# A change to a kernel

A Trainium2 kernel in raw Bass. Each change is traced through the code before it is run; then its result is given, and at the end why.

## The inputs

From the reference program:

~~~python
kernel_name = 'mk_hybrid_d1_jaxref_r8_e373a1'
~~~

The reference program's inputs, by name, type and shape:

~~~text
L0_attn_a_x: float32 [2, 1024, 128]
L0_attn_a_W_q: float32 [128, 1024]
L0_attn_a_W_k: float32 [128, 1024]
L0_attn_a_W_v: float32 [128, 1024]
L0_attn_a_content_bias: float32 [16, 64]
L0_attn_a_relative_bias: float32 [16, 64]
L0_attn_a_W_rel: float32 [64, 64]
L0_attn_a_b_rel: float32 [64]
L0_attn_a_W_o: float32 [1024, 128]
L0_attn_a_b_o: float32 [128]
L0_attn_b_w_qkv: float32 [128, 384]
L0_attn_b_b_qkv: float32 [384]
L0_attn_b_w_out: float32 [128, 128]
L0_attn_b_b_out: float32 [128]
L0_ffn_W_r: float32 [128, 128]
L0_ffn_W_k: float32 [128, 128]
L0_ffn_W_v: float32 [128, 128]
L0_ffn_mu_r: float32 [128]
L0_ffn_mu_k: float32 [128]
~~~

## The kernel

This version passes the check below. Parts that the changes do not touch are left out, as marked.

~~~python
from contextlib import ExitStack
import numpy as np
import concourse.bass as bass
from concourse import mybir
P = 128
E = 128
NB, NT = 2, 1024
BLK = NT // P
H, D = 16, 64
NP_ = H // 2
CH = 512
CB = CH // P
NC = NB * NT // CH
HALVES = NT // CH
HALO = 16
SUB = 32
WIN = SUB + 2 * HALO
NW = CH // SUB
CK = CH + 2 * HALO
KH = CK // 2
SIDE = WIN
EDGE = HALO + SIDE
XC = CK + 2 * SIDE
NX = NW + 2
HB, DB = 16, 8
PARTS = 3
KROWS = PARTS * PARTS * DB
EPS = 1e-5
INF = 10000.0
SCALE = 1.0 / float(np.sqrt(np.float32(H * D)))
ALU = mybir.AluOpType
ACT = mybir.ActivationFunctionType
AX = mybir.AxisListType
# ... lines 34 to 44 left out
        for blk in range(CB):
# ... lines 46 to 60 left out
def layouts(i):
# ... lines 62 to 67 left out
    return {
# ... lines 69 to 75 left out
        "brel": np.tile(a["L0_attn_a_b_rel"], 2)[:, None],
# ... lines 77 to 82 left out
class NormSems:
    def __init__(self, sem, name):
        (self.st, self.mv, self.lnv, self.rstd, self.xh, self.t_ps, self.t_ev) = (
            sem(f"{name}_{n}") for n in ("st", "mv", "lnv", "rstd", "xh", "t_ps", "t_ev"))
class FfnSet:
    def __init__(self, sem, name, bank, xh, out, mix, prev, k, e, s, stats):
        self.bank, self.xh, self.out, self.mix, self.prev, self.k, self.e, self.s = bank, xh, out, mix, prev, k, e, s
        self.stat, self.mv, self.lnv, self.rstd = stats
        self.ln = NormSems(sem, name)
        (self.s_prev, self.s_mix, self.s_r_ps, self.s_k_ps, self.s_relu, self.s_sq, self.s_exp, self.s_one, self.s_sig,
         self.s_v_ps, self.s_gate, self.s_out) = (
            sem(f"{name}_{n}") for n in "prev mix r_ps k_ps relu sq exp one sig v_ps gate out".split())
def program(nc, ins, out_dram, split_dram, rq_dram):
    ctx = ExitStack()
    with ctx:
        def sb(name, shape, dt=F32):
            return ctx.enter_context(nc.sbuf_tensor(name, shape, dt))
        def sem(name):
            return ctx.enter_context(nc.semaphore(name))
        ps = ctx.enter_context(nc.psum_tensor("ps", [P, 8, 512], F32))
        x_tok = sb("x_tok", [P, NB * BLK, E])
        ident = sb("ident", [P, P])
# ... lines 105 to 113 left out
        wr_t = sb("wr_t_sb", [P, E])
        wk_t = sb("wk_t_sb", [P, E])
        wv2_t = sb("wv2_t_sb", [P, E])
# ... lines 117 to 160 left out
        x1 = sb("x1", [P, CB, E])
        xh = sb("xh", [P, CB, E])
        fx = sb("fx", [P, NB, NT + 1])
        x_mid = x_tok
        second = lambda lo, hi: arena[:, 12288 + lo * CH:12288 + hi * CH]
        pair_of = lambda v: v.rearrange("p (a t) -> p a t", a=2)
        blocks_of = lambda v: v.rearrange("p (k e) -> p k e", e=E)
        F = [FfnSet(sem, "f0", 5, xh[:], x1[:], sb("fmix", [P, 2, CH])[:], sb("fprev", [P, 2, CH])[:],
                    sb("fk", [P, CH])[:], sb("fe", [P, CH])[:], sb("fs", [P, CH])[:], (stat, mv, lnv, rstd)),
             FfnSet(sem, "f1", 1, blocks_of(second(0, 1)), blocks_of(second(1, 2)), pair_of(second(2, 4)),
                    pair_of(second(4, 6)), xT[:, 0, 0:CH], second(6, 7), second(7, 8),
                    (stat[:, CB:], mv[:, CB:], lnv[:, CB:], rstd[:, CB:]))]
        x3t = arena[:, 12288:12800]
# ... lines 174 to 193 left out
        lnb = NormSems(sem, "b")
        ln_end = [NormSems(sem, f"end{b}") for b in range(NB)]
        f_exp, f_relu, f_gate = F[0].s_exp, F[0].s_relu, F[0].s_gate
# ... lines 197 to 201 left out
        (wf_done, den_act, ln_done, r_act, r_free, item_ps, item_done, b_bias) = map(sem, names)
        out_stored = [sem(f"out_stored{k}") for k in range(NB)]
        stack_in, rqx_in, z_ev, g_done = ([sem(f"{n}{s}") for s in range(2)]
                                                  for n in ("stack_in", "rqx_in", "z_ev", "g_done"))
# ... lines 206 to 217 left out
        def zh_view(v, par):
            return zh[:, par::2, 2 * v * SUB:(2 * v + 2) * SUB].rearrange("p g (w t) -> p w g t", w=2)
        def ln_stats(d, f, q, n, src):
            d.memset(idle[:, 0:1], 0.0)
            for blk in range(CB):
                ins_ = d.bn_stats(f.stat[:, blk, :], src(blk))
            ins_.then_inc(q.st, 1)
            d.wait_ge(q.st, n + 1)
            d.memset(idle[:, 1:2], 0.0)
            for blk in range(CB):
                ins_ = d.bn_aggr(f.mv[:, blk, :], f.stat[:, blk, :])
            ins_.then_inc(q.mv, 1)
        def ln_apply(d, f, q, n, src):
            d.wait_ge(q.mv, n + 1)
            d.wait_ge(q.rstd, n + 1)
            for blk in range(CB):
                ins_ = d.tensor_scalar(f.xh[:, blk, :], src(blk), f.mv[:, blk, 0:1], f.rstd[:, blk:blk + 1], ALU.subtract, ALU.mult)
            ins_.then_inc(q.xh, 1)
        def ln_act(a, f, q, n):
            a.wait_ge(q.mv, n + 1)
            a.activation(f.lnv[:, 0:CB], f.mv[:, 0:CB, 1], ACT.Ln, bias=eps[:, 0:1]).then_inc(q.lnv, 1)
            a.wait_ge(q.lnv, n + 1)
            a.activation(f.rstd[:, 0:CB], f.lnv[:, 0:CB], ACT.Exp, scale=-0.5).then_inc(q.rstd, 1)
        def fx_at(b, hf, back=0):
            return fx[:, bass.ds(b, 1), bass.ds(hf * CH + 1 - back, CH)].rearrange("p a t -> p (a t)")
        def ffn_turn(t, f, n):
            t.wait_ge(f.ln.xh, n + 1)
            t.wait_ge(f.s_exp, n + START)
            for blk in range(CB):
                mm = t.transpose(ps[:, f.bank, blk * P:(blk + 1) * P], f.xh[:, blk, :], ident[:])
            mm.then_inc(f.ln.t_ps, 1)
        def ffn_key_gate(t, f, n):
            t.wait_ge(f.s_mix, n * 2 + 2)
            t.wait_ge(f.s_relu, n + START)
            t.matmul(ps[:, f.bank + 1, :], wk_t[:], f.mix[:, 1, :], start=True, stop=True).then_inc(f.s_k_ps, 1)
            t.wait_ge(f.ln.t_ev, n + 1)
            for blk in range(CB):
                mm = t.matmul(ps[:, f.bank, blk * P:(blk + 1) * P], f.mix[:, 0, blk * P:(blk + 1) * P], wr_t[:], start=True, stop=True)
            mm.then_inc(f.s_r_ps, 1)
        def ffn_value(t, f, n):
            t.wait_ge(f.s_sq, n + 1)
            t.wait_ge(f.s_gate, n + START)
            for blk in range(CB):
                mm = t.matmul(ps[:, f.bank + 2, blk * P:(blk + 1) * P], f.k[:, blk * P:(blk + 1) * P], wv2_t[:], start=True, stop=True)
            mm.then_inc(f.s_v_ps, 1)
        def ffn_turned(a, f, n, b, hf):
            a.wait_ge(f.ln.t_ps, n + 1)
            a.copy(fx_at(b, hf), ps[:, f.bank, :]).then_inc(f.ln.t_ev, 1)
        def relu_square(a, f, n):
            a.wait_ge(f.s_k_ps, n + 1)
            a.wait_ge(f.s_v_ps, n + START)
            a.activation(f.k, ps[:, f.bank + 1, :], ACT.Relu).then_inc(f.s_relu, 1)
            a.wait_ge(f.s_relu, n + 1 + START)
            a.activation(f.k, f.k, ACT.Square).then_inc(f.s_sq, 1)
        def ffn_act(a, f, n):
            relu_square(a, f, n)
            a.wait_ge(f.s_r_ps, n + 1)
            a.wait_ge(f.s_one, n + START)
            a.activation(f.e, ps[:, f.bank, :], ACT.Exp, scale=-1.0).then_inc(f.s_exp, 1)
        def ffn_mix(d, f, n, b, hf):
            d.wait_ge(f.ln.t_ev, n + 1)
            for k in (1, 0):
                d.tensor_scalar(f.prev[:, k, :], fx_at(b, hf, 1), mu_rest[:, k:k + 1], None, ALU.mult).then_inc(f.s_prev, 1)
            for m, k in enumerate((1, 0)):
                d.wait_ge(f.s_prev, n * 2 + m + 1)
                d.scalar_tensor_tensor(f.mix[:, k, :], fx_at(b, hf), mu[:, k:k + 1], f.prev[:, k, :], ALU.mult, ALU.add).then_inc(f.s_mix, 1)
        def ffn_sigmoid(d, f, n):
            d.wait_ge(f.s_exp, n + 1 + START)
            d.tensor_scalar(f.s, f.e, 1.0, None, ALU.add).then_inc(f.s_one, 1)
            d.wait_ge(f.s_one, n + 1 + START)
            d.reciprocal(f.s, f.s).then_inc(f.s_sig, 1)
        def ffn_gate(d, f, n, res, dst):
            d.wait_ge(f.s_sig, n + 1)
            d.wait_ge(f.s_v_ps, n + 1 + START)
            d.tensor_tensor(f.s, ps[:, f.bank + 2, :], f.s, ALU.mult).then_inc(f.s_gate, 1)
            d.wait_ge(f.s_gate, n + 1 + START)
            d.tensor_tensor(dst, f.s.rearrange("p (k e) -> p k e", e=E), res, ALU.add).then_inc(f.s_out, 1)
        QUARTERS = [(F[1 - b], hf + (NC if b == 1 else 0), b, hf) for b in range(NB) for hf in range(HALVES)]
        def in_order(text, **parts):
            for word in text.split():
                parts[word[:-1]](*QUARTERS[int(word[-1])])
        def end_stats(d, b):
            d.memset(idle[:, 0:1], 0.0)
            for blk in range(b * BLK, (b + 1) * BLK):
                ins_ = d.bn_stats(stat[:, blk, :], x_mid[:, blk, :])
            ins_.then_inc(ln_end[b].st, 1)
            d.wait_ge(ln_end[b].st, 1)
            for blk in range(b * BLK, (b + 1) * BLK):
                ins_ = d.bn_aggr(mv[:, blk, :], stat[:, blk, :])
            ins_.then_inc(ln_end[b].mv, 1)
# ... lines 308 to 313 left out
        WU_BANKS, WVO_BANKS = (6, 7, 0, 1), (2, 3, 6, 7)
        START, START_DMA = 1, 16
        RF = 5
        first = {
            "sp": (parts_stored, rq_stored, *out_stored),
            "pool": (rot_done, norm_done, b_rot, g_done[0], g_done[1]),
            "pe": (s_ps, pt_ps, pv_ps, y_ps, k_ps, b_qk_t, *(f.s_v_ps for f in F)),
            "act": (q_ev, k_ev, pt_ev, b_rqt, b_hi, b_exp, b_mid, exp_done, *(f.s_exp for f in F), *(f.s_relu for f in F)),
            "dve": (u_ev, x1_done, s_masked, b_qkv, b_elu, b_r1, b_lo, *(f.s_gate for f in F), *(f.s_one for f in F)),
# ... lines 323 to 328 left out
        NI = NB * NP_ // 2
        ACT_LIST = [0, 1, 2, 4, 5, 6, 8, 9, 10, 12, 13, 15, 14]
        NA = len(ACT_LIST)
        ITEMS = [("U", 0), ("U", 1), ("U", 2), ("U", 3), ("O", 0), ("U", 4), ("U", 5), ("O", 1), ("U", 6)]
        PER = len(ITEMS)
        def turn_no(i, s):
            return 2 * i + s
        def items_of(it):
            if isinstance(it, int) and it == 0:
                return [x for x in ITEMS if x[0] == "U"], 0
            return ITEMS, it * PER - 2
        def before(i, s):
            return (i, 0) if s else (i - 1, 1)
        def if_any(eng, s, n):
            if not isinstance(n, int) or n > 0:
                eng.wait_ge(s, n)
# ... lines 345 to 362 left out
        def behind(eng, s, per, c):
            if not isinstance(c, int):
                eng.wait_ge(s, (c - 1) * per + START)
# ... lines 366 to 520 left out
        def _(pe):
# ... lines 522 to 557 left out
            def pe_chunk(c, back):
# ... lines 559 to 586 left out
                def turn_probs(p):
                    t.wait_ge(norm_done, c * NP_ + p + 1 + START)
                    t.wait_ge(pt_ev, c * NP_ + p + START)
                    for blk in range(CB):
                        mm = t.transpose(ps[:, 7, blk * P:(blk + 1) * P], pr[:, p % 2, blk].rearrange("p h w -> p (h w)"), ident[:])
                    mm.then_inc(pt_ps, 1)
                def values_out(blk):
                    t.wait_ge(ze_ev, c * 8 + 2 * blk + 2)
                    t.wait_ge(zo_ev, c * 8 + 2 * blk + 2)
                    dst = ps[:, 4, blk * P:(blk + 1) * P]
                    for h in range(H):
                        t.matmul(dst, zh[:, h, blk * P:(blk + 1) * P], wvo[:, h, :], start=(h == 0), stop=False)
                    mm = t.matmul(dst, ones[:], bo[:], start=False, stop=True)
                    if blk == CB - 1:
                        mm.then_inc(y_ps, 1)
# ... lines 602 to 605 left out
                    for k in range(4 * k5, min(4 * k5 + 4, NX)):
                        mm = t.transpose(ps[:, bank, (k % 4) * P:(k % 4 + 1) * P], xc[:, k * SUB:k * SUB + P], ident[:])
                    mm.then_inc(xw_ps, 1)
                steps = pe_background(c - 1) if back else [nothing] * (NW // 2 + 2)
                t.wait_ge(xc_ready, c + 1)
                proj(0)
                behind(t, b_rqt, 1, c)
# ... lines 613 to 625 left out
                    if p >= 2:
                        turn_probs(p - 2)
                    scores(p)
                turn_probs(NP_ - 2)
                turn_probs(NP_ - 1)
                t.wait_ge(s_masked, c * NP_ + NP_ + START)
                t.wait_ge(pt_ev, c * NP_ + NP_ + START)
                t.wait_ge(q_ev, c * NP_ + NP_ + START)
                t.wait_ge(u_ev, c * NP_ + NP_ + START)
                t.wait_ge(k_ev, c * NP_ + NP_ + START)
                for v in range(NW // 2):
                    if v >= 2:
                        t.wait_ge(ze_ev, c * 8 + v - 1)
# ... lines 639 to 644 left out
                                          xw[rows, w + 2 * (1 - par), :], pt[rows, :, w * SUB:(w + 1) * SUB], start=True, stop=True)
                            if w2:
                                mm.then_inc(pv_ps, 1)
                    if v < NW // 2 - 1:
                        steps[v + 1]()
                    if v % 2 and v > 1:
                        values_out(v // 2 - 1)
                steps[NW // 2]()
                values_out(CB - 1)
                steps[NW // 2 + 1]()
            def pe_background(n):
                def turn_out():
                    t.wait_ge(b_rqt, n + START)
                    t.wait_ge(b_hi, 2 * n + START)
                    t.wait_ge(b_r1, 2 * n + START)
                    ffn_turn(t, F[0], n)
                def turn_mid():
                    t.wait_ge(lnb.xh, n + 1)
                    t.wait_ge(f_exp, n + 1 + START)
                    for blk in range(CB):
                        mm = t.transpose(ps[:, 5, blk * P:(blk + 1) * P], xh[:, blk, :], ident[:])
                    mm.then_inc(lnb.t_ps, 1)
                def project(side):
                    t.wait_ge((lnb.t_ev, f_relu, f_gate)[side], n + 1 + (START if side else 0))
                    for blk in range(CB):
                        mm = t.matmul(ps[:, 5 + side, blk * P:(blk + 1) * P], x3t[:, blk * P:(blk + 1) * P],
                                      wqkv[:, side * E:(side + 1) * E], start=True, stop=True)
                    mm.then_inc(b_qkv_ps, 1)
                def projections():
                    for side in range(3):
                        project(side)
                def turn_qk():
                    t.wait_ge(b_elu, n + 1 + START)
                    t.wait_ge(b_qkv, n * 3 + 3 + START)
                    for side in range(2):
                        for blk in range(CB):
                            mm = t.transpose(ps[:, 6 + side, blk * P:(blk + 1) * P], qkv[:, side, blk], ident[:])
                        mm.then_inc(b_qk_t, 1)
                def turn_rotated():
                    t.wait_ge(b_rot, n * 2 + 1 + START)
                    for blk in range(CB):
                        mm = t.transpose(ps[:, 5, blk * P:(blk + 1) * P], rq[:, blk, :], ident[:])
                    mm.then_inc(b_rq_t, 1)
                return [nothing, turn_out, lambda: ffn_key_gate(t, F[0], n), lambda: ffn_value(t, F[0], n), nothing,
                        turn_mid, projections, nothing, turn_qk, turn_rotated]
            def den(s, gi, ih, bank):
                h, jb = gi % 2, gi // 2
                return t.matmul(ps[:, bank, :], ks[0:KROWS, s, h, jb * P:(jb + 1) * P],
                                qs[0:KROWS, s, h, ih * 512:(ih + 1) * 512], start=True, stop=True)
            def den_a(i, s, n):
                no = turn_no(i, s) * NA + n
                bank = 2 * ((s * NA + n) % 2)
# ... lines 697 to 712 left out
            def item(i, s, k):
                items, base = items_of(turn_no(i, s))
                kind, j = items[k]
                bank = 4 + (s + k) % 2
                if_any(t, item_done, base + k - 1)
                if kind == "U":
                    mm = den(s, 4 * (j // 2) + 3, j % 2, bank)
                else:
                    mm = output(*before(i, s), j, bank)
                mm.then_inc(item_ps, 1)
            def z(i, s, jb, ih):
                it, m = turn_no(i, s), jb // 2
                t.wait_ge(r_act, it * NA + 3 * m + (2 if jb % 2 == 0 else 3 if m < 3 else 4))
                if jb % 2:
                    lst, base = items_of(it)
                    t.wait_ge(item_done, base + lst.index(("U", 2 * m + ih if m < 3 else 6)) + 1)
                for h in range(2):
                    mm = t.matmul(ps[D * h:D * (h + 1), 6 + ih, :], wf[:, s, h, jb].rearrange("p a d -> p (a d)"),
                                  r_buf[:, 4 * (m % 2) + 2 * (jb % 2) + h, ih * 512:(ih + 1) * 512],
                                  start=(jb == 0), stop=(jb == BLK - 1))
                return mm
            ORDER = ["u a a z z u a z z", "u u a a z z u a z z", "u a a z z u a z z a", "u a a z z u a z z"]
            def next_turn(i, s):
                return (i, 1) if s == 0 else (i + 1, 0)
            def turn_pe(i, s):
                it = turn_no(i, s)
                more = s == 0 or not isinstance(i, int) or i < NI - 1
                lst, _ = items_of(it)
                ahead_a = [(i, s, n) for n in range(3, NA)] + ([(*next_turn(i, s), n) for n in range(3)] if more else [])
                ahead_u = [(i, s, k) for k in range(2, len(lst))] + ([(*next_turn(i, s), k) for k in range(2)] if more else [])
                done, waited = 0, False
                for m in range(4):
                    for x in ORDER[m].split():
                        if x in ("a", "u"):
                            if not {"a": ahead_a, "u": ahead_u}[x]:
                                continue
                            which = {"a": ahead_a, "u": ahead_u}[x].pop(0)
                            if which[1] != s and not waited:
                                t.wait_ge(stack_in[which[1]], (which[0] + 1) * 192)
                                waited = True
                            {"a": den_a, "u": item}[x](*which)
                        elif x == "z":
                            if done == 0:
                                t.wait_ge(wf_done, it + 1)
                                pi, ps_ = before(i, s)
                                if_any(t, z_ev[ps_], pi + 1)
                            mm = z(i, s, done // 2, done % 2)
                            done += 1
                            if done % 4 == 0:
                                mm.then_inc(r_free, 1)
            def ahead():
                t.wait_ge(stack_in[0], 192)
                t.wait_ge(x1_done, NC + START)
                item(0, 0, 0)
                for n in range(3):
                    den_a(0, 0, n)
            chunks(t, pe_chunk, pe_background, ahead)
            t.wait_ge(b_rqt, NC + START)
            item(0, 0, 1)
            t.wait_ge(b_r1, 2 * NC + START)
            turns(t, turn_pe)
            parts_pe = dict(turn=lambda f, n, b, hf: ffn_turn(t, f, n), key=lambda f, n, b, hf: ffn_key_gate(t, f, n),
# ... lines 775 to 785 left out
        def _(act):
# ... lines 787 to 805 left out
            def act_chunk(c, back):
                def evac_proj(p):
                    a.wait_ge(q_ps, c * NP_ + p + 1)
                    a.wait_ge(s_ps, c * NP_ + max(p - 1, 0) + START)
                    a.activation(qt[0:D, p % 2, 0, :], ps[0:D, 0, :], ACT.Identity, bias=cb_pair[0:D, p:p + 1])
                    a.activation(qt[D:P, p % 2, 1, :], ps[D:P, 0, :], ACT.Identity, bias=cb_pair[D:P, p:p + 1]).then_inc(q_ev, 1)
                    a.wait_ge(k_ps, c * NP_ + p + 1 + START)
                    for par in range(2):
                        rows = slice(D * par, D * par + D)
                        ins_ = a.activation(kt[rows, p % 2, par, :].rearrange("p (a t) -> p a t", a=2), ps[rows, 3:5, 0:KH],
                                            ACT.Identity, bias=brel[rows, 0:1])
                    ins_.then_inc(k_ev, 1)
                def exp_s(p):
                    a.wait_ge(sub_done, c * NP_ + p + 1)
                    a.wait_ge(pt_ps, c * NP_ + max(p - 1, 0) + START)
                    a.activation(pr[:, p % 2], sm[:, p % 2], ACT.Exp, scale=SCALE).then_inc(exp_done, 1)
                def evac_probs(p):
                    a.wait_ge(pt_ps, c * NP_ + p + 1 + START)
                    a.copy(pt[:, p, :], ps[:, 7, :]).then_inc(pt_ev, 1)
                def evac_windows(k5):
                    a.wait_ge(xw_ps, c * 5 + k5 + 1)
                    if k5 == 0:
                        a.wait_ge(pv_ps, c * 16 + START)
                    n = min(4, NX - 4 * k5)
                    a.copy(xw[:, 4 * k5:4 * k5 + n, :], ps[:, 5 + k5 % 3, 0:n * E].rearrange("p (w e) -> p w e", w=n)).then_inc(xw_ev, 1)
                steps = act_background(c - 1) if back else [nothing] * (NW // 2 + 2)
                evac_proj(0)
                for k5 in range(3):
                    evac_windows(k5)
# ... lines 835 to 838 left out
                behind(a, b_qk_t, 2, c)
                behind(a, b_r1, 2, c)
                for p in range(NP_ + 1):
                    if p >= 1:
                        exp_s(p - 1)
                    if p > 0 and p + 1 < NP_:
                        evac_proj(p + 1)
                    if p >= 2:
                        evac_probs(p - 2)
                evac_probs(NP_ - 1)
                steps[0]()
                for v in range(NW // 2):
                    a.wait_ge(pv_ps, c * 16 + 2 * v + 1 + START)
                    a.wait_ge(y_ps, c + START)
                    a.copy(zh_view(v, 0), ps[:, 2 * (v % 2), :].rearrange("p (w g t) -> p w g t", w=2, g=NP_)).then_inc(ze_ev, 1)
                    steps[v + 1]()
                steps[NW // 2 + 1]()
            def act_background(n):
                b, hf = n // HALVES, n % HALVES
                def turned():
                    a.wait_ge(lnb.t_ps, n + 1)
                    a.copy(x3t, ps[:, 5, :]).then_inc(lnb.t_ev, 1)
                def exp_neg():
                    for side in range(2):
                        a.wait_ge(b_min, n * 2 + side + 1)
                        a.activation(qk_neg[:, side], qk_neg[:, side], ACT.Exp).then_inc(b_exp, 1)
                def split():
                    a.wait_ge(parts_stored, n * 32 + START_DMA)
                    for side in range(2):
                        a.wait_ge(b_qk_t, n * 2 + side + 1 + START)
                        a.copy(parts[:, side, 0, :], ps[:, 6 + side, :]).then_inc(b_hi, 1)
                    for side in range(2):
                        a.wait_ge(b_r1, n * 2 + side + 1 + START)
                        a.copy(parts[:, side, 1, :], rest[:, side, :]).then_inc(b_mid, 1)
                def rotated():
                    a.wait_ge(b_rq_t, n + 1)
                    a.copy(rqt, ps[:, 5, :]).then_inc(b_rqt, 1)
                def first():
                    a.wait_ge(rq_stored, n * 16 + START_DMA)
                    ffn_act(a, F[0], n)
                return [lambda: ln_act(a, F[0], F[0].ln, n), lambda: ffn_turned(a, F[0], n, b, hf), first, nothing,
                        lambda: ln_act(a, F[0], lnb, n), turned, exp_neg, nothing, split, rotated]
            def parts_of(s, n):
                k = (s * NA + n) % 2
                gi = ACT_LIST[n]
                r = r_buf[:, gi % 8, :]
                if gi == 15:
                    return ps[:, 2 * k, :], r[:, 512:1024]
                return ps[:, 2 * k:2 * k + 2, :].rearrange("p a t -> p (a t)"), r
            def log(i, s, n):
                no = turn_no(i, s) * NA + n
                src, dst = parts_of(s, n)
                a.wait_ge(den_act, no + 1)
                a.wait_ge(r_free, turn_no(i, s) * 4 + ACT_LIST[n] // 4 - 1 + RF)
                a.activation(dst, src, ACT.Ln).then_inc(ln_done, 1)
            def inv(i, s, n):
# ... lines 895 to 912 left out
            def ahead():
                log(0, 0, 0)
                for n in range(2):
                    log(0, 0, n + 1)
                    inv(0, 0, n)
# ... lines 918 to 921 left out
            def gate(f, n, b, hf):
                a.wait_ge(f.s_r_ps, n + 1)
                a.wait_ge(f.s_gate, n + START)
                a.activation(f.e, ps[:, f.bank, :], ACT.Sigmoid).then_inc(f.s_exp, 1)
            parts_act = dict(turned=lambda f, n, b, hf: ffn_turned(a, f, n, b, hf),
                             square=lambda f, n, b, hf: relu_square(a, f, n), gate=gate)
            in_order("turned0 square0", **parts_act)
            end_rstd(a, 1)
            a.wait_ge(rq_stored, NC * 16 + START_DMA)
            in_order("gate0 turned1 turned2 square1 gate1 square2 gate2 turned3 square3 gate3", **parts_act)
        @block.vector
        def _(dve):
# ... lines 934 to 967 left out
            def dve_chunk(c, back):
# ... lines 969 to 975 left out
                def mask_max(p):
                    d.wait_ge(s_ps, c * NP_ + p + 1 + START)
                    d.wait_ge(exp_done, c * NP_ + max(p - 1, 0) + START)
                    src = ps[:, 5 + p % 2, :].rearrange("p (k h w) -> p k h w", h=2, w=WIN)
                    for par in range(2):
                        ins_ = d.scalar_tensor_tensor(sm[:, p % 2, :, par, :], src[:, :, par, :], head_const[:, 2 * p + par:2 * p + par + 1],
                                                      mask[:, bass.ds(hf, 1)].rearrange("p a k w -> p (a k) w"), ALU.add, ALU.add)
                    ins_.then_inc(s_masked, 1)
                    d.wait_ge(s_masked, c * NP_ + p + 1 + START)
                    d.tensor_reduce(mx[:, p % 2, :], sm[:, p % 2].rearrange("p k h w -> p (k h) w"), AX.X, ALU.max).then_inc(mx_done, 1)
                def total(p):
                    d.wait_ge(exp_done, c * NP_ + p + 1 + START)
                    d.tensor_reduce(tot[:, p % 2, :], pr[:, p % 2].rearrange("p k h w -> p (k h) w"), AX.X, ALU.add).then_inc(sum_done, 1)
                    d.wait_ge(sum_done, c * NP_ + p + 1)
                    d.wait_ge(norm_done, c * NP_ + max(p - 1, 0) + START)
                    d.reciprocal(rtot[:, p % 2, :], tot[:, p % 2, :]).then_inc(rec_done, 1)
                steps = dve_background(c - 1) if back else [nothing] * (NW // 2 + 2)
                d.wait_ge(k_ps, c * NP_ + START)
                if back:
                    d.wait_ge(xw_ps, c * 5)
                d.tensor_copy(xc[:], xT[:, bass.ds(b, 1), bass.ds(hf * CH, XC)].rearrange("p a t -> p (a t)")).then_inc(xc_ready, 1)
                behind(d, b_exp, 2, c)
                behind(d, b_elu, 1, c)
# ... lines 999 to 1006 left out
                        total(p - 1)
                    if p < NP_:
                        mask_max(p)
                steps[0]()
                for v in range(NW // 2):
                    d.wait_ge(pv_ps, c * 16 + 2 * v + 2 + START)
                    d.wait_ge(y_ps, c + START)
                    d.tensor_copy(zh_view(v, 1), ps[:, 2 * (v % 2) + 1, :].rearrange("p (w g t) -> p w g t", w=2, g=NP_)).then_inc(zo_ev, 1)
                    steps[v + 1]()
                d.wait_ge(y_ps, c + 1 + START)
                d.tensor_tensor(x1[:], ps[:, 4, :].rearrange("p (k e) -> p k e", e=E), x_tok[:, bass.ds(c * CB, CB), :],
                                ALU.add).then_inc(x1_done, 1)
            def dve_background(n):
                b, hf = n // HALVES, n % HALVES
                x_c = x_mid[:, bass.ds(n * CB, CB), :]
                mid = lambda k: x_mid[:, bass.ds(n * CB + k, 1), :].rearrange("p a e -> p (a e)")
                bias = lambda side: bqkv[:, side * E:(side + 1) * E].unsqueeze(1).broadcast_to([P, CB, E])
                def norm_in():
                    d.wait_ge(x1_done, n + 1 + START)
                    ln_stats(d, F[0], F[0].ln, n, lambda k: x1[:, k, :])
                    ln_apply(d, F[0], F[0].ln, n, lambda k: x1[:, k, :])
                def mix():
                    d.wait_ge(b_rot, 2 * n + START)
                    ffn_mix(d, F[0], n, b, hf)
                def gate_norm():
                    ffn_gate(d, F[0], n, x1[:], x_c)
                    d.wait_ge(F[0].s_out, n + 1)
                    ln_stats(d, F[0], lnb, n, mid)
                    ln_apply(d, F[0], lnb, n, mid)
                    d.wait_ge(lnb.xh, n + 1)
                    d.tensor_tensor(x_c, x_c, bout[:].unsqueeze(1).broadcast_to([P, CB, E]), ALU.add).then_inc(b_bias, 1)
                def add_bias():
                    for side in range(3):
                        dst = qkv[:, side] if side < 2 else v_tok[:, bass.ds(n * CB, CB), :]
                        d.wait_ge(b_qkv_ps, n * 3 + side + 1)
                        d.tensor_tensor(dst, ps[:, 5 + side, :].rearrange("p (k e) -> p k e", e=E), bias(side), ALU.add).then_inc(b_qkv, 1)
                        if side < 2:
                            d.wait_ge(b_qkv, n * 3 + side + 1 + START)
                            d.tensor_scalar(qk_neg[:, side], qkv[:, side].rearrange("p k n -> p (k n)"), 0.0, None, ALU.min).then_inc(b_min, 1)
                def elu_one():
                    d.wait_ge(b_exp, n * 2 + 2 + START)
                    flat = qkv[:].rearrange("p a k n -> p (a k n)")
                    d.scalar_tensor_tensor(flat, flat, 0.0, qk_neg[:].rearrange("p a t -> p (a t)"), ALU.max, ALU.add).then_inc(b_elu, 1)
                def split():
                    for side in range(2):
                        d.wait_ge(b_hi, n * 2 + side + 1 + START)
                        d.tensor_tensor(rest[:, side, :], ps[:, 6 + side, :], parts[:, side, 0, :], ALU.subtract).then_inc(b_r1, 1)
                    for side in range(2):
                        d.wait_ge(b_mid, n * 2 + side + 1 + START)
                        d.wait_ge(b_r1, n * 2 + side + 1 + START)
                        d.tensor_tensor(parts[:, side, 2, :], rest[:, side, :], parts[:, side, 1, :], ALU.subtract).then_inc(b_lo, 1)
                return [norm_in, mix, nothing, lambda: ffn_sigmoid(d, F[0], n), gate_norm,
                        nothing, add_bias, elu_one, split, nothing]
            def take(i, s, k):
                it = turn_no(i, s)
                lst, base = items_of(it)
                kind, j = lst[k]
                bank = 4 + (s + k) % 2
                if kind == "U":
                    m = j // 2
                    d.wait_ge(r_free, it * 4 + m - 1 + RF)
                    d.wait_ge(item_ps, base + k + 1)
                    d.reciprocal(r_buf[:, (4 * m + 3) % 8, (j % 2) * 512:(j % 2 + 1) * 512], ps[:, bank, :]).then_inc(item_done, 1)
                else:
                    b = turn_no(*before(i, s)) // NP_
# ... lines 1072 to 1081 left out
            def norm(f, n, b, hf):
# ... lines 1083 to 1086 left out
                for blk in range(CB):
                    at = b * BLK + hf * CB + blk
                    ins_ = d.tensor_scalar(f.xh[:, blk, :], x_mid[:, at, :], mv[:, at, 0:1], rstd[:, at:at + 1], ALU.subtract, ALU.mult)
                ins_.then_inc(f.ln.xh, 1)
            def mix(f, n, b, hf):
                if hf:
                    d.wait_ge(f.s_r_ps, n)
                ffn_mix(d, f, n, b, hf)
            def gate(f, n, b, hf):
                d.wait_ge(f.s_exp, n + 1 + START)
                d.wait_ge(f.s_v_ps, n + 1 + START)
                if hf:
                    d.wait_ge(f.s_out, n)
                d.tensor_tensor(f.s, ps[:, f.bank + 2, :], f.e, ALU.mult).then_inc(f.s_gate, 1)
            total = NB * NP_ * PER - 2
            end_stats(d, 0)
            in_order("norm0 mix0", norm=norm, mix=mix)
# ... lines 1104 to 1113 left out
def kernel(**inputs):
# ... lines 1115 to 1120 left out
    ins = {k: nc.dram_tensor(f"in_{k}", v.shape, mybir.dt.from_np(v.dtype), kind="ExternalInput").ap() for k, v in arrays.items()}
    out = nc.dram_tensor("out", [NB * NT // CH, P, CB, E], F32, kind="ExternalOutput").ap()
    split = nc.dram_tensor("split_parts", [2, NB, PARTS, P, NT], BF16, kind="Internal").ap()
    rq = nc.dram_tensor("rotated_q", [NB, P, NT], F32, kind="Internal").ap()
# ... lines 1125 to 1129 left out
~~~

## The check

Each version is built for the chip and then run in the instruction-level simulator with its race detector on. The run must end, and the outputs must be finite and agree with the reference within bounds. A version can fail by a data race, a semaphore race, a deadlock, NaN or inf, wrong values, a read of memory that it has not written, or a refusal by the build. The simulator fills memory that was never written with NaN and refuses most reads of bytes that still belong to an earlier tile.

## Change 1, to the kernel above

~~~diff
--- before.py
+++ after.py
@@ -85,8 +85,9 @@
         (self.st, self.mv, self.lnv, self.rstd, self.xh, self.t_ps, self.t_ev) = (
             sem(f"{name}_{n}") for n in ("st", "mv", "lnv", "rstd", "xh", "t_ps", "t_ev"))
 class FfnSet:
-    def __init__(self, sem, name, bank, xh, out, mix, prev, k, e, s, stats):
-        self.bank, self.xh, self.out, self.mix, self.prev, self.k, self.e, self.s = bank, xh, out, mix, prev, k, e, s
+    def __init__(self, sem, name, banks, xh, out, mix, prev, k, e, s, stats):
+        self.gate_bank, self.key_bank, self.value_bank = banks
+        self.xh, self.out, self.mix, self.prev, self.k, self.e, self.s = xh, out, mix, prev, k, e, s
         self.stat, self.mv, self.lnv, self.rstd = stats
         self.ln = NormSems(sem, name)
         (self.s_prev, self.s_mix, self.s_r_ps, self.s_k_ps, self.s_relu, self.s_sq, self.s_exp, self.s_one, self.s_sig,
@@ -165,9 +166,9 @@
         second = lambda lo, hi: arena[:, 12288 + lo * CH:12288 + hi * CH]
         pair_of = lambda v: v.rearrange("p (a t) -> p a t", a=2)
         blocks_of = lambda v: v.rearrange("p (k e) -> p k e", e=E)
-        F = [FfnSet(sem, "f0", 5, xh[:], x1[:], sb("fmix", [P, 2, CH])[:], sb("fprev", [P, 2, CH])[:],
+        F = [FfnSet(sem, "f0", (0, 1, 4), xh[:], x1[:], sb("fmix", [P, 2, CH])[:], sb("fprev", [P, 2, CH])[:],
                     sb("fk", [P, CH])[:], sb("fe", [P, CH])[:], sb("fs", [P, CH])[:], (stat, mv, lnv, rstd)),
-             FfnSet(sem, "f1", 1, blocks_of(second(0, 1)), blocks_of(second(1, 2)), pair_of(second(2, 4)),
+             FfnSet(sem, "f1", (2, 3, 5), blocks_of(second(0, 1)), blocks_of(second(1, 2)), pair_of(second(2, 4)),
                     pair_of(second(4, 6)), xT[:, 0, 0:CH], second(6, 7), second(7, 8),
                     (stat[:, CB:], mv[:, CB:], lnv[:, CB:], rstd[:, CB:]))]
         x3t = arena[:, 12288:12800]
@@ -244,36 +245,36 @@
             t.wait_ge(f.ln.xh, n + 1)
             t.wait_ge(f.s_exp, n + START)
             for blk in range(CB):
-                mm = t.transpose(ps[:, f.bank, blk * P:(blk + 1) * P], f.xh[:, blk, :], ident[:])
+                mm = t.transpose(ps[:, f.gate_bank, blk * P:(blk + 1) * P], f.xh[:, blk, :], ident[:])
             mm.then_inc(f.ln.t_ps, 1)
         def ffn_key_gate(t, f, n):
             t.wait_ge(f.s_mix, n * 2 + 2)
             t.wait_ge(f.s_relu, n + START)
-            t.matmul(ps[:, f.bank + 1, :], wk_t[:], f.mix[:, 1, :], start=True, stop=True).then_inc(f.s_k_ps, 1)
+            t.matmul(ps[:, f.key_bank, :], wk_t[:], f.mix[:, 1, :], start=True, stop=True).then_inc(f.s_k_ps, 1)
             t.wait_ge(f.ln.t_ev, n + 1)
             for blk in range(CB):
-                mm = t.matmul(ps[:, f.bank, blk * P:(blk + 1) * P], f.mix[:, 0, blk * P:(blk + 1) * P], wr_t[:], start=True, stop=True)
+                mm = t.matmul(ps[:, f.gate_bank, blk * P:(blk + 1) * P], f.mix[:, 0, blk * P:(blk + 1) * P], wr_t[:], start=True, stop=True)
             mm.then_inc(f.s_r_ps, 1)
         def ffn_value(t, f, n):
             t.wait_ge(f.s_sq, n + 1)
             t.wait_ge(f.s_gate, n + START)
             for blk in range(CB):
-                mm = t.matmul(ps[:, f.bank + 2, blk * P:(blk + 1) * P], f.k[:, blk * P:(blk + 1) * P], wv2_t[:], start=True, stop=True)
+                mm = t.matmul(ps[:, f.value_bank, blk * P:(blk + 1) * P], f.k[:, blk * P:(blk + 1) * P], wv2_t[:], start=True, stop=True)
             mm.then_inc(f.s_v_ps, 1)
         def ffn_turned(a, f, n, b, hf):
             a.wait_ge(f.ln.t_ps, n + 1)
-            a.copy(fx_at(b, hf), ps[:, f.bank, :]).then_inc(f.ln.t_ev, 1)
+            a.copy(fx_at(b, hf), ps[:, f.gate_bank, :]).then_inc(f.ln.t_ev, 1)
         def relu_square(a, f, n):
             a.wait_ge(f.s_k_ps, n + 1)
             a.wait_ge(f.s_v_ps, n + START)
-            a.activation(f.k, ps[:, f.bank + 1, :], ACT.Relu).then_inc(f.s_relu, 1)
+            a.activation(f.k, ps[:, f.key_bank, :], ACT.Relu).then_inc(f.s_relu, 1)
             a.wait_ge(f.s_relu, n + 1 + START)
             a.activation(f.k, f.k, ACT.Square).then_inc(f.s_sq, 1)
         def ffn_act(a, f, n):
             relu_square(a, f, n)
             a.wait_ge(f.s_r_ps, n + 1)
             a.wait_ge(f.s_one, n + START)
-            a.activation(f.e, ps[:, f.bank, :], ACT.Exp, scale=-1.0).then_inc(f.s_exp, 1)
+            a.activation(f.e, ps[:, f.gate_bank, :], ACT.Exp, scale=-1.0).then_inc(f.s_exp, 1)
         def ffn_mix(d, f, n, b, hf):
             d.wait_ge(f.ln.t_ev, n + 1)
             for k in (1, 0):
@@ -289,7 +290,7 @@
         def ffn_gate(d, f, n, res, dst):
             d.wait_ge(f.s_sig, n + 1)
             d.wait_ge(f.s_v_ps, n + 1 + START)
-            d.tensor_tensor(f.s, ps[:, f.bank + 2, :], f.s, ALU.mult).then_inc(f.s_gate, 1)
+            d.tensor_tensor(f.s, ps[:, f.value_bank, :], f.s, ALU.mult).then_inc(f.s_gate, 1)
             d.wait_ge(f.s_gate, n + 1 + START)
             d.tensor_tensor(dst, f.s.rearrange("p (k e) -> p k e", e=E), res, ALU.add).then_inc(f.s_out, 1)
         QUARTERS = [(F[1 - b], hf + (NC if b == 1 else 0), b, hf) for b in range(NB) for hf in range(HALVES)]
@@ -606,7 +607,8 @@
                     for k in range(4 * k5, min(4 * k5 + 4, NX)):
                         mm = t.transpose(ps[:, bank, (k % 4) * P:(k % 4 + 1) * P], xc[:, k * SUB:k * SUB + P], ident[:])
                     mm.then_inc(xw_ps, 1)
-                steps = pe_background(c - 1) if back else [nothing] * (NW // 2 + 2)
+                turn_in, key_gate, value, turn_mid, projections, turn_qk, turn_rotated = (
+                    pe_background(c - 1) if back else [nothing] * 7)
                 t.wait_ge(xc_ready, c + 1)
                 proj(0)
                 behind(t, b_rqt, 1, c)
@@ -626,13 +628,19 @@
                     if p >= 2:
                         turn_probs(p - 2)
                     scores(p)
+                t.wait_ge(q_ev, c * NP_ + NP_ + START)
+                t.wait_ge(u_ev, c * NP_ + NP_ + START)
+                t.wait_ge(k_ev, c * NP_ + NP_ + START)
+                turn_in()
+                key_gate()
                 turn_probs(NP_ - 2)
+                value()
                 turn_probs(NP_ - 1)
                 t.wait_ge(s_masked, c * NP_ + NP_ + START)
                 t.wait_ge(pt_ev, c * NP_ + NP_ + START)
-                t.wait_ge(q_ev, c * NP_ + NP_ + START)
-                t.wait_ge(u_ev, c * NP_ + NP_ + START)
-                t.wait_ge(k_ev, c * NP_ + NP_ + START)
+                if back:
+                    t.wait_ge(f_exp, c + START)
+                    t.wait_ge(f_relu, c + START)
                 for v in range(NW // 2):
                     if v >= 2:
                         t.wait_ge(ze_ev, c * 8 + v - 1)
@@ -645,27 +653,32 @@
                                           xw[rows, w + 2 * (1 - par), :], pt[rows, :, w * SUB:(w + 1) * SUB], start=True, stop=True)
                             if w2:
                                 mm.then_inc(pv_ps, 1)
-                    if v < NW // 2 - 1:
-                        steps[v + 1]()
+                    if v == 2:
+                        turn_mid()
+                        if back:
+                            t.wait_ge(f_gate, c + START)
                     if v % 2 and v > 1:
                         values_out(v // 2 - 1)
-                steps[NW // 2]()
+                    if v == 3:
+                        projections()
+                    if v == 6:
+                        turn_qk()
+                turn_rotated()
                 values_out(CB - 1)
-                steps[NW // 2 + 1]()
             def pe_background(n):
-                def turn_out():
+                def turn_mid():
                     t.wait_ge(b_rqt, n + START)
                     t.wait_ge(b_hi, 2 * n + START)
                     t.wait_ge(b_r1, 2 * n + START)
-                    ffn_turn(t, F[0], n)
-                def turn_mid():
                     t.wait_ge(lnb.xh, n + 1)
-                    t.wait_ge(f_exp, n + 1 + START)
                     for blk in range(CB):
                         mm = t.transpose(ps[:, 5, blk * P:(blk + 1) * P], xh[:, blk, :], ident[:])
                     mm.then_inc(lnb.t_ps, 1)
+                def value():
+                    t.wait_ge(x1_done, n + 1 + START)
+                    ffn_value(t, F[0], n)
                 def project(side):
-                    t.wait_ge((lnb.t_ev, f_relu, f_gate)[side], n + 1 + (START if side else 0))
+                    t.wait_ge(lnb.t_ev, n + 1)
                     for blk in range(CB):
                         mm = t.matmul(ps[:, 5 + side, blk * P:(blk + 1) * P], x3t[:, blk * P:(blk + 1) * P],
                                       wqkv[:, side * E:(side + 1) * E], start=True, stop=True)
@@ -685,8 +698,8 @@
                     for blk in range(CB):
                         mm = t.transpose(ps[:, 5, blk * P:(blk + 1) * P], rq[:, blk, :], ident[:])
                     mm.then_inc(b_rq_t, 1)
-                return [nothing, turn_out, lambda: ffn_key_gate(t, F[0], n), lambda: ffn_value(t, F[0], n), nothing,
-                        turn_mid, projections, nothing, turn_qk, turn_rotated]
+                return [lambda: ffn_turn(t, F[0], n), lambda: ffn_key_gate(t, F[0], n), value, turn_mid, projections,
+                        turn_qk, turn_rotated]
             def den(s, gi, ih, bank):
                 h, jb = gi % 2, gi // 2
                 return t.matmul(ps[:, bank, :], ks[0:KROWS, s, h, jb * P:(jb + 1) * P],
@@ -731,7 +744,7 @@
                                   r_buf[:, 4 * (m % 2) + 2 * (jb % 2) + h, ih * 512:(ih + 1) * 512],
                                   start=(jb == 0), stop=(jb == BLK - 1))
                 return mm
-            ORDER = ["u a a z z u a z z", "u u a a z z u a z z", "u a a z z u a z z a", "u a a z z u a z z"]
+            ORDER = "u a a z u z a z z u u a a z u z a z z u a a z u z a z z a u a a z u z a z z"
             def next_turn(i, s):
                 return (i, 1) if s == 0 else (i + 1, 0)
             def turn_pe(i, s):
@@ -762,7 +775,9 @@
                                 mm.then_inc(r_free, 1)
             def ahead():
                 t.wait_ge(stack_in[0], 192)
-                t.wait_ge(x1_done, NC + START)
+                t.wait_ge(f_exp, NC + START)
+                t.wait_ge(f_relu, NC + START)
+                t.wait_ge(f_gate, NC + START)
                 item(0, 0, 0)
                 for n in range(3):
                     den_a(0, 0, n)
@@ -828,7 +843,8 @@
                         a.wait_ge(pv_ps, c * 16 + START)
                     n = min(4, NX - 4 * k5)
                     a.copy(xw[:, 4 * k5:4 * k5 + n, :], ps[:, 5 + k5 % 3, 0:n * E].rearrange("p (w e) -> p w e", w=n)).then_inc(xw_ev, 1)
-                steps = act_background(c - 1) if back else [nothing] * (NW // 2 + 2)
+                ln_first, turned, key_gate, ln_mid, turned_mid, exp_neg, split, rotated = (
+                    act_background(c - 1) if back else [nothing] * 8)
                 evac_proj(0)
                 for k5 in range(3):
                     evac_windows(k5)
@@ -839,20 +855,31 @@
                 behind(a, b_qk_t, 2, c)
                 behind(a, b_r1, 2, c)
                 for p in range(NP_ + 1):
+                    if p == NP_:
+                        turned()
                     if p >= 1:
                         exp_s(p - 1)
                     if p > 0 and p + 1 < NP_:
                         evac_proj(p + 1)
+                    if p == 3:
+                        ln_first()
+                    if p == NP_:
+                        key_gate()
                     if p >= 2:
                         evac_probs(p - 2)
                 evac_probs(NP_ - 1)
-                steps[0]()
                 for v in range(NW // 2):
                     a.wait_ge(pv_ps, c * 16 + 2 * v + 1 + START)
                     a.wait_ge(y_ps, c + START)
                     a.copy(zh_view(v, 0), ps[:, 2 * (v % 2), :].rearrange("p (w g t) -> p w g t", w=2, g=NP_)).then_inc(ze_ev, 1)
-                    steps[v + 1]()
-                steps[NW // 2 + 1]()
+                    if v == 1:
+                        ln_mid()
+                    if v == 2:
+                        turned_mid()
+                    if v == 4:
+                        exp_neg()
+                split()
+                rotated()
             def act_background(n):
                 b, hf = n // HALVES, n % HALVES
                 def turned():
@@ -876,8 +903,8 @@
                 def first():
                     a.wait_ge(rq_stored, n * 16 + START_DMA)
                     ffn_act(a, F[0], n)
-                return [lambda: ln_act(a, F[0], F[0].ln, n), lambda: ffn_turned(a, F[0], n, b, hf), first, nothing,
-                        lambda: ln_act(a, F[0], lnb, n), turned, exp_neg, nothing, split, rotated]
+                return [lambda: ln_act(a, F[0], F[0].ln, n), lambda: ffn_turned(a, F[0], n, b, hf), first,
+                        lambda: ln_act(a, F[0], lnb, n), turned, exp_neg, split, rotated]
             def parts_of(s, n):
                 k = (s * NA + n) % 2
                 gi = ACT_LIST[n]
@@ -922,7 +949,7 @@
             def gate(f, n, b, hf):
                 a.wait_ge(f.s_r_ps, n + 1)
                 a.wait_ge(f.s_gate, n + START)
-                a.activation(f.e, ps[:, f.bank, :], ACT.Sigmoid).then_inc(f.s_exp, 1)
+                a.activation(f.e, ps[:, f.gate_bank, :], ACT.Sigmoid).then_inc(f.s_exp, 1)
             parts_act = dict(turned=lambda f, n, b, hf: ffn_turned(a, f, n, b, hf),
                              square=lambda f, n, b, hf: relu_square(a, f, n), gate=gate)
             in_order("turned0 square0", **parts_act)
@@ -989,7 +1016,8 @@
                     d.wait_ge(sum_done, c * NP_ + p + 1)
                     d.wait_ge(norm_done, c * NP_ + max(p - 1, 0) + START)
                     d.reciprocal(rtot[:, p % 2, :], tot[:, p % 2, :]).then_inc(rec_done, 1)
-                steps = dve_background(c - 1) if back else [nothing] * (NW // 2 + 2)
+                norm_stats, norm_in, mix, sigmoid, gate, norm_mid, add_bias, elu_one, split, _ = (
+                    dve_background(c - 1) if back else [nothing] * 10)
                 d.wait_ge(k_ps, c * NP_ + START)
                 if back:
                     d.wait_ge(xw_ps, c * 5)
@@ -1007,12 +1035,20 @@
                         total(p - 1)
                     if p < NP_:
                         mask_max(p)
-                steps[0]()
+                    if p == 2:
+                        norm_stats()
+                    if p == 4:
+                        norm_in()
+                    if p == NP_ - 1:
+                        mix()
+                sigmoid()
                 for v in range(NW // 2):
                     d.wait_ge(pv_ps, c * 16 + 2 * v + 2 + START)
                     d.wait_ge(y_ps, c + START)
                     d.tensor_copy(zh_view(v, 1), ps[:, 2 * (v % 2) + 1, :].rearrange("p (w g t) -> p w g t", w=2, g=NP_)).then_inc(zo_ev, 1)
-                    steps[v + 1]()
+                    if v in (0, 1, 4, 5):
+                        {0: gate, 1: norm_mid, 4: add_bias, 5: elu_one}[v]()
+                split()
                 d.wait_ge(y_ps, c + 1 + START)
                 d.tensor_tensor(x1[:], ps[:, 4, :].rearrange("p (k e) -> p k e", e=E), x_tok[:, bass.ds(c * CB, CB), :],
                                 ALU.add).then_inc(x1_done, 1)
@@ -1021,17 +1057,19 @@
                 x_c = x_mid[:, bass.ds(n * CB, CB), :]
                 mid = lambda k: x_mid[:, bass.ds(n * CB + k, 1), :].rearrange("p a e -> p (a e)")
                 bias = lambda side: bqkv[:, side * E:(side + 1) * E].unsqueeze(1).broadcast_to([P, CB, E])
-                def norm_in():
+                def norm_stats():
                     d.wait_ge(x1_done, n + 1 + START)
                     ln_stats(d, F[0], F[0].ln, n, lambda k: x1[:, k, :])
+                def norm_in():
                     ln_apply(d, F[0], F[0].ln, n, lambda k: x1[:, k, :])
                 def mix():
                     d.wait_ge(b_rot, 2 * n + START)
                     ffn_mix(d, F[0], n, b, hf)
-                def gate_norm():
+                def gate():
                     ffn_gate(d, F[0], n, x1[:], x_c)
                     d.wait_ge(F[0].s_out, n + 1)
                     ln_stats(d, F[0], lnb, n, mid)
+                def norm_mid():
                     ln_apply(d, F[0], lnb, n, mid)
                     d.wait_ge(lnb.xh, n + 1)
                     d.tensor_tensor(x_c, x_c, bout[:].unsqueeze(1).broadcast_to([P, CB, E]), ALU.add).then_inc(b_bias, 1)
@@ -1055,8 +1093,8 @@
                         d.wait_ge(b_mid, n * 2 + side + 1 + START)
                         d.wait_ge(b_r1, n * 2 + side + 1 + START)
                         d.tensor_tensor(parts[:, side, 2, :], rest[:, side, :], parts[:, side, 1, :], ALU.subtract).then_inc(b_lo, 1)
-                return [norm_in, mix, nothing, lambda: ffn_sigmoid(d, F[0], n), gate_norm,
-                        nothing, add_bias, elu_one, split, nothing]
+                return [norm_stats, norm_in, mix, lambda: ffn_sigmoid(d, F[0], n), gate, norm_mid, add_bias, elu_one, split,
+                        nothing]
             def take(i, s, k):
                 it = turn_no(i, s)
                 lst, base = items_of(it)
@@ -1097,7 +1135,7 @@
                 d.wait_ge(f.s_v_ps, n + 1 + START)
                 if hf:
                     d.wait_ge(f.s_out, n)
-                d.tensor_tensor(f.s, ps[:, f.bank + 2, :], f.e, ALU.mult).then_inc(f.s_gate, 1)
+                d.tensor_tensor(f.s, ps[:, f.value_bank, :], f.e, ALU.mult).then_inc(f.s_gate, 1)
             total = NB * NP_ * PER - 2
             end_stats(d, 0)
             in_order("norm0 mix0", norm=norm, mix=mix)
~~~

### Trace

1. The diff, hunk by hunk.
 - `FfnSet` takes `banks`: F[0] moves from PSUM 5, 6, 7 to gate 0, key 1, value 4. F[1] moves from 1, 2, 3 to 2, 3, 5.
 - The FFN helpers rename their bank operands.
 - `pe_chunk` unpacks 7 steps, moves `turn_in`, `key_gate` and `value` among the last `turn_probs`, adds waits on `f_exp`, `f_relu` and `f_gate`, and moves the later steps to v = 2, 3, 6 and the end.
 - `pe_background`: `turn_mid` takes the `b_rqt`, `b_hi`, `b_r1` waits. `value` adds `x1_done`. `project` waits only on `lnb.t_ev`.
 - `ORDER` changes from a list of four strings to one string.
 - PE `ahead` waits on `f_exp`, `f_relu`, `f_gate` instead of `x1_done`.
 - `act_chunk` and `dve_chunk` place their steps inside the p and v loops. DVE splits `norm_in` and `gate_norm` in two.

2. Do F[0]'s new banks collide inside a chunk? Bank 0 holds the q projection, banks 3 and 4 the k projection, and banks 0 to 3 the later PV products. Before `turn_in()` PE now waits `q_ev`, `u_ev`, `k_ev` at `c * NP_ + NP_ + START`, so all eight evacuations are complete. Before the v loop PE waits `f_exp` and `f_relu` at `c + START`. With n = c - 1 these are this step's Exp (bank 0) and Relu (bank 1). Bank 4 is read by `ffn_gate`, and `values_out(0)`, issued at v = 3, follows `t.wait_ge(f_gate, c + START)` at v = 2. Those waits cover the banks.

3. Is there a cycle around p = 7 and 8 (c = 1, n = 0)?
 - PE issues `scores(7)`, then `turn_in` needs `f.ln.xh` 1, which DVE gives at p = 4, with `rstd` from ACT's `ln_first` at p = 3.
 - DVE at p = 7 runs `total(6)`, `mask_max(7)`, then `mix`, which needs `t_ev`. ACT's `turned()` opens p = 8, after `exp_s(6)` and `evac_probs(5)`.
 - PE `key_gate` then gets `s_mix` 2. ACT's `exp_s(7)` needs `mask_max(7)`, which precedes `mix`.
 - ACT's `key_gate` yields `s_sq` before `evac_probs(6)`. PE's `turn_probs(6)` needs only `pt_ev` through item 5. `value` needs `s_sq`, and `turn_probs(7)` needs `evac_probs(6)`.

 The printed waits form a chain with no cycle there. Pool's part is left out.

4. The v loop. DVE's `gate` at v = 0 follows `sigmoid`. `norm_mid` at v = 1 needs ACT's `ln_mid` at v = 1. PE's `turn_mid` comes after the PV products of v = 2, and ACT's `turned_mid` at its v = 2. `projections` at v = 3 serves `add_bias` at v = 4, `exp_neg` at ACT v = 4 and `elu_one` at DVE v = 5. `turn_qk` at PE v = 6 waits `b_elu`. Each producer's own PV inputs are issued earlier. `turn_rotated` waits `b_rot`, whose Pool code is left out.

5. Removed waits. `project` loses `f_relu` and `f_gate`, which guarded banks 6 and 7 when F[0] used them. Those banks' users now are scores and probabilities, covered by `s_masked` and `pt_ev` before the v loop, and the previous split, covered by `b_hi` and `b_r1` in `turn_mid`. In SBUF, `xh` is rewritten by `norm_mid` only after DVE saw `ln.t_ev` in `mix`, so PE's first transpose of it is over.

6. The tail background and `ahead`. `item(0, 0, 0)` uses bank 4 + (0 + 0) % 2 = 4, and `den_a` uses pairs starting at bank 0 or 2. The new waits on `f_exp`, `f_relu`, `f_gate` at NC + START name the last readers of banks 0, 1 and 4. `chunks` is left out, so how it consumes lists of 7, 8 and 10 steps cannot be read.

7. Now `ORDER`. After the change it is `"u a a z u z a z z u u a a z ..."`, a plain string. Does the consumer change with it? The hunk with `ORDER` is `-731,7 +744,7`, and the next is `-762,7 +775,9`. Both have an offset of 13, and nothing between them is altered. `turn_pe` therefore still reads
 `for m in range(4):` / `for x in ORDER[m].split():`.
 - m = 0: `ORDER[0]` is `"u"`, giving one "u".
 - m = 1: `ORDER[1]` is `" "`, and its split is empty.
 - m = 2: `ORDER[2]` is `"a"`, giving one "a".
 - m = 3: `ORDER[3]` is `" "`, empty.

 One turn thus issues one item and one `den_a`, with no z at all. Formerly ORDER[0] alone gave four z tokens. This raises no Python error.

8. Running the turns by hand.
 - Before them: items 0 and 1 of turn 0, and `den_a` n = 0, 1, 2.
 - Turn 0 (i = 0, s = 0): "u" pops (0, 0, 2), which waits `item_done` ≥ 0 + 2 - 1 = 1. "a" pops (0, 0, 3). `ahead_a` and `ahead_u` are then discarded.
 - Issued in total: 3 items and 4 `den_a`. `items_of(0)` has 7 items and NA is 13. No z runs, so `mm.then_inc(r_free, 1)` never executes and `wf_done` is never waited on.
 - Turn 1 (i = 0, s = 1): lists are rebuilt, and the first "u" is `item(0, 1, 2)`. Here `base` = 1 * 9 - 2 = 7, so `if_any(t, item_done, 8)`.
 - DVE's `take` waits `item_ps` ≥ base + k + 1 before each `item_done` increment. PE has issued three items, so `item_done` cannot exceed 3. PE blocks at 8 for ever.

9. Does any other engine free PE? ACT's `log(0, 0, n)` waits `den_act` ≥ n + 1, which matches 13 logs a turn. With 4 `den_a` issued it stops at n = 4. DVE stops at item 3 of turn 0, waiting `item_ps` ≥ 4. PE, the sole issuer of `den` and `item`, is itself at the wait for 8. The three queues wait on each other. `turns`, `turn_act` and `turn_dve` are left out, but the printed waits in `log`, `take` and `item` already fix these counts.

10. Could a race come first in this phase? The missing z also skips the `stack_in[1]` wait, so `den_a(0, 1, 3)` would read the second `ks` slot with no printed wait on its load. In turn 1, however, "u" precedes "a", and PE is held at `item(0, 1, 2)` before that read. No such race is reached.

11. F[1]'s value bank 5 and F[0]'s bank 4 against the last `output` items: the PE lines after `parts_pe` are left out, so this stays open. It lies after the turns in PE's order and cannot be reached first.

12. Weighing. The chunk phase closes on its printed waits. The string `ORDER` indexed by `ORDER[m]` is certain on every schedule: PE issues too few items and no z, and stops at `item_done` ≥ 8 while at most 3 can arrive. The forecast is a deadlock in the second turn.

Verdict before the run: it deadlocks (chance of passing: 3 in 100).

### Result

The version deadlocked.

~~~text
DeadlockException: Deadlock detected!
simulate(): machine quiescent with 12 timeline(s) still parked — deadlock:
  Core 0: PE waits for DVE, DVE waits for PE.
  The program has branches, so an instruction said to be still to come may never run.
  Core 0: PE is stuck at I-2167 (Matmult, kernel.py:705): item_done (Sem225) is 3 and must be >= 8. DVE I-4062 (Reciprocal, kernel.py:1107) would add 1, but DVE is stuck at it; 50 more instructions would add to it.
  Core 0: DVE is stuck at I-4062 (Reciprocal, kernel.py:1107): item_ps (Sem224) is 3 and must be >= 4. PE I-2167 (Matmult, kernel.py:705) would add 1, but PE is stuck at it; 6 more instructions would add to it.
  Core 0: SP is stuck at I-4458 (FusedRegOps, just before kernel.py:395): r_free (Sem223) is 5 and must be >= 9. Everything found on this core that adds to it has run; PE I-801 (EventSemaphore, just before kernel.py:529) is the last in program order.
  Core 0: PL is stuck at I-645 (EventSemaphore, just before kernel.py:510): z_ev0 (Sem233) is 0 and must be >= 1. ACT I-2872 (TensorCopy, kernel.py:929) would add 1, but comes 37 instructions after I-2811, where ACT is stuck; 2 more instructions would add to it.
  Core 0: ACT is stuck at I-2
~~~

## Trying a fix

Steps 7 to 9 found it: PE's `item_done` is 3 and must be >= 8, DVE's `item_ps` is 3 and must be >= 4. ACT's entry is cut. `ORDER[m]` needs four token strings again; making `ORDER` a list keeps the new interleaving and leaves `turn_pe` alone.

~~~diff
--- before.py
+++ after.py
@@ -745,5 +745,5 @@
                                   start=(jb == 0), stop=(jb == BLK - 1))
                 return mm
-            ORDER = "u a a z u z a z z u u a a z u z a z z u a a z u z a z z a u a a z u z a z z"
+            ORDER = ["u a a z u z a z z", "u u a a z u z a z z", "u a a z u z a z z a", "u a a z u z a z z"]
             def next_turn(i, s):
                 return (i, 1) if s == 0 else (i + 1, 0)
~~~

Each turn again has 9 u, 13 a and 16 z tokens, four z per string, so `r_free` advances four times. Moving one u ahead of the second z adds no circular wait: that item needs only the item two before it. The open risk is the tail, reached now for the first time, where F[1]'s value bank 5 meets the last output items behind left-out lines. That bank clash is the main doubt; a pass is still likelier. Chance of passing: 85 in 100.

The patched version passed the check.

The run confirms the repair in the simulator; the patched version was not run on a chip. The patch cures the fault: four strings give `ORDER[m]` real tokens. It adds no wait and keeps the bank moves and the new token order; only the flat form of `ORDER` is given up. The forecast's bank 5 worry rested on left-out lines. The pass raised nothing there, but no run tested the bank moves alone.

## Why change 1 failed

Indexing a list of strings yields a token string, while indexing a string yields one character, and `.split()` raises no error on either. The rule comes from the code: PE is the only printed issuer of the items DVE waits for, so its token list must meet the other engines' counts. Before the change, `ORDER` being a list protected the loop. A chip would hang as well: the waits are unsatisfiable in the program itself, which the Trainium skill's page "Debugging Trainium Hangs" lists as a cause of hangs.

The trace in hindsight. The forecast was right, and step 7 decided it.
- Step 1, "place their steps inside the p and v loops": not all of them. DVE's `sigmoid()` stands between the two loops, and `split()` on both engines and ACT's `rotated()` stand after the v loop.
- Step 3, "`turn_probs(6)` needs only `pt_ev` through item 5": it also waits `norm_done` at `c * NP_ + p + 1 + START`, whose Pool code is left out.
- Step 5, "Those banks' users now are scores and probabilities": banks 6 and 7 also take window transposes, as `ps[:, 5 + k5 % 3, ...]` in `evac_windows` shows.
- Step 9, "The three queues wait on each other": the cycle is PE and DVE. ACT is parked outside it.
- Step 10, "the missing z also skips the `stack_in[1]` wait": the wait is in the branch for u and a tokens and runs at the first entry of the next turn that is popped. It is skipped because the turn has too few u and a tokens to reach such an entry, not because z is missing.

Steps 3, 4, 6 and 11 leaned on left-out lines. The patched version keeps the bank moves and step placement, so those doubts close for the simulator only. With its full token strings, the loop also issues the `stack_in` wait that step 10 found skipped.

To carry over. When a schedule table changes type, such as a list of strings becoming one string, check that every consumer's indexing and splitting still fit it, then count the tokens one turn really issues against the semaphore totals the other engines expect.
